# Edge cell-sum products and their read-out moved into the last pair of round 0, with a reordered first pair on VectorE

A Trainium2 kernel in raw Bass, reviewed for correctness before it was run.

## The reference

~~~python
import numpy as np
import jax
import jax.numpy as jnp
def _softmax(x, axis=-1):
    return jax.nn.softmax(x, axis=axis)
def _gelu(x):
    return jax.nn.gelu(x, approximate=True)
def _silu(x):
    return jax.nn.silu(x)
def _sigmoid(x):
    return jax.nn.sigmoid(x)
def _layernorm(x, axis=-1, eps=1e-05):
    m = jnp.mean(x, axis=axis, keepdims=True)
    v = jnp.var(x, axis=axis, keepdims=True)
    return (x - m) / jnp.sqrt(v + eps)
def _scatter_add(tgt, idx, src, axis=0):
    return tgt.at[idx].add(src)
def _segment_sum(src, seg, n):
    return jax.ops.segment_sum(src, seg, n)
kernel_name = 'mk_gnn_ffn_d2_gnn_r32_d45c2d'
def setup_inputs(seed: int=0):
    np.random.seed(seed)
    _w = jnp.asarray
    def _rec_inputs():
        import jax
        import jax.numpy as jnp
        _gk = jax.random.key(seed)
        x = -0.0002928 + 1 * jax.random.normal(jax.random.fold_in(_gk, 1), (256, 512), jnp.float32)
        _s = jax.random.randint(jax.random.fold_in(_gk, 2), (2048,), 0, 256, jnp.int32)
        _d = jax.random.randint(jax.random.fold_in(_gk, 3), (2048,), 0, 256, jnp.int32)
        _loop = jnp.arange(256, dtype=jnp.int32)
        src = jnp.concatenate([_s, _d, _loop])
        dst = jnp.concatenate([_d, _s, _loop])
        _o = jnp.argsort(dst, stable=True)
        src = src[_o]
        dst = dst[_o]
        edge_type_32 = jax.random.randint(jax.random.fold_in(_gk, 13), (4352,), 0, 32, jnp.int32)
        edge_weight1 = jax.random.uniform(jax.random.fold_in(_gk, 14), (4352, 1), jnp.float32, 0.0, 0.999996)
        return (x, src, dst, edge_type_32, edge_weight1)
    x, src, dst, edge_type_32, edge_weight1 = _rec_inputs()
    def _L0_gnn_setup():
        import jax, jax.numpy as jnp
        import numpy as np
        N_NODES = 256
        N_EDGES = 8192
        D_IN = 512
        D_OUT = 512
        key = jax.random.key(seed)
        k1, k2, k3 = jax.random.split(key, 3)
        x = jax.random.normal(k1, (N_NODES, D_IN), dtype=jnp.float32)
        edge_index = jax.random.randint(k2, (2, N_EDGES), 0, N_NODES, dtype=jnp.int64)
        weight = jax.random.normal(k3, (D_IN, D_OUT), dtype=jnp.float32)
        bias = jnp.zeros((D_OUT,), dtype=jnp.float32)
        return {'x': x, 'edge_index': edge_index, 'weight': weight, 'bias': bias}
    _L0_gnn_all = _L0_gnn_setup()
    _L0_gnn_in = {k: v for k, v in _L0_gnn_all.items() if k in ('weight', 'bias')}
    del _L0_gnn_all
    def _L0_ffn_setup():
        import jax, jax.numpy as jnp
        import numpy as np
        DIM = 512
        MOE_DIM = 256
        E = 64
        G = 8
        TOPK_G = 4
        K = 8
        SCALE = 2.5
        CAP = 1024
        def _gate(x2, gate_w, gate_b):
            T = x2.shape[0]
            scores = jax.nn.sigmoid(x2 @ gate_w.T)
            s = (scores + gate_b).reshape(T, G, E // G)
            group_scores = jax.lax.top_k(s, 2)[0].sum(-1)
            top_groups = jax.lax.top_k(group_scores, TOPK_G)[1]
            gmask = jnp.zeros((T, G), bool).at[jnp.arange(T)[:, None], top_groups].set(True)
            s = jnp.where(gmask[..., None], s, -jnp.inf).reshape(T, E)
            idx = jax.lax.top_k(s, K)[1]
            w = jnp.take_along_axis(scores, idx, axis=1)
            w = w / w.sum(-1, keepdims=True) * SCALE
            return (w, idx)
        def _moe_forward(x, gate_w, gate_b, w1, w3, w2):
            shape = x.shape
            x2 = x.reshape(-1, DIM)
            T = x2.shape[0]
            w, idx = _gate(x2, gate_w, gate_b)
            flat_e = idx.reshape(-1)
            oh = (flat_e[:, None] == jnp.arange(E)[None, :]).astype(jnp.int32)
            pos = (jnp.cumsum(oh, axis=0) * oh).sum(-1) - 1
            x_rep = jnp.repeat(x2, K, axis=0)
            xb = jnp.zeros((E, CAP, DIM), x2.dtype).at[flat_e, pos].set(x_rep, mode='drop')
            h = jax.nn.silu(jnp.einsum('ecd,edm->ecm', xb, w1)) * jnp.einsum('ecd,edm->ecm', xb, w3)
            yb = jnp.einsum('ecm,emd->ecd', h, w2)
            y = yb.at[flat_e, pos].get(mode='fill', fill_value=0.0) * w.reshape(-1)[:, None]
            return y.reshape(T, K, DIM).sum(1).reshape(shape)
        key = jax.random.key(seed)
        ks = jax.random.split(key, 6)
        x = jax.random.normal(ks[0], (4, 512, DIM), jnp.float32)
        gate_w = jax.random.normal(ks[1], (E, DIM), jnp.float32) / np.sqrt(DIM).astype(np.float32)
        gate_b = jax.random.normal(ks[2], (E,), jnp.float32) * 0.01
        w1 = jax.random.normal(ks[3], (E, DIM, MOE_DIM), jnp.float32) / np.sqrt(DIM).astype(np.float32)
        w3 = jax.random.normal(ks[4], (E, DIM, MOE_DIM), jnp.float32) / np.sqrt(DIM).astype(np.float32)
        w2 = jax.random.normal(ks[5], (E, MOE_DIM, DIM), jnp.float32) / np.sqrt(MOE_DIM).astype(np.float32)
        return {'x': x, 'gate_w': gate_w, 'gate_b': gate_b, 'w1': w1, 'w3': w3, 'w2': w2}
    _L0_ffn_all = _L0_ffn_setup()
    _L0_ffn_in = {k: v for k, v in _L0_ffn_all.items() if k in ('gate_w', 'gate_b', 'w1', 'w3', 'w2')}
    del _L0_ffn_all
    def _L1_gnn_setup():
        import jax, jax.numpy as jnp
        import numpy as np
        N_NODES = 625
        N_EDGES = 10000
        IN_FEAT = 512
        OUT_FEAT = 512
        NUM_RELS = 32
        NUM_BASES = 8
        key = jax.random.key(seed)
        ks = jax.random.split(key, 8)
        x = jax.random.normal(ks[0], (N_NODES, IN_FEAT), dtype=jnp.float32)
        bases = jax.random.normal(ks[1], (NUM_BASES, IN_FEAT, OUT_FEAT), dtype=jnp.float32) * (1.0 / np.sqrt(IN_FEAT))
        w_comp = jax.random.normal(ks[2], (NUM_RELS, NUM_BASES), dtype=jnp.float32) * (1.0 / np.sqrt(NUM_BASES))
        h_bias = jnp.zeros((OUT_FEAT,), dtype=jnp.float32)
        norm = jax.random.uniform(ks[3], (N_EDGES, 1), dtype=jnp.float32)
        src = jax.random.randint(ks[4], (N_EDGES,), 0, N_NODES, dtype=jnp.int32)
        dst = jax.random.randint(ks[5], (N_EDGES,), 0, N_NODES, dtype=jnp.int32)
        etype = jnp.sort(jax.random.randint(ks[6], (N_EDGES,), 0, NUM_RELS, dtype=jnp.int32))
        return {'x': x, 'bases': bases, 'w_comp': w_comp, 'h_bias': h_bias, 'norm': norm, 'src': src, 'dst': dst, 'etype': etype}
    _L1_gnn_all = _L1_gnn_setup()
    _L1_gnn_in = {k: v for k, v in _L1_gnn_all.items() if k in ('bases', 'w_comp', 'h_bias')}
    del _L1_gnn_all
    def _L1_ffn_setup():
        import jax, jax.numpy as jnp
        import numpy as np
        BINS = jnp.array([-1.5, -1.0, -0.5, 0.0, 0.5, 1.0, 1.5], dtype=jnp.float32)
        N_BINS = BINS.shape[0] + 1
        INDEX = 0
        key = jax.random.key(seed)
        k1, k2 = jax.random.split(key)
        x = jax.random.normal(k1, (8, 128, 512), dtype=jnp.float32)
        W = jax.random.normal(k2, (N_BINS, 512, 512), dtype=jnp.float32) * 0.02
        return {'x': x, 'W': W}
    _L1_ffn_all = _L1_ffn_setup()
    _L1_ffn_in = {k: v for k, v in _L1_ffn_all.items() if k in ('W',)}
    del _L1_ffn_all
    return {'x': x, 'src': src, 'dst': dst, 'edge_type_32': edge_type_32, 'edge_weight1': edge_weight1, 'L0_gnn_weight': _L0_gnn_in['weight'], 'L0_gnn_bias': _L0_gnn_in['bias'], 'L0_ffn_gate_w': _L0_ffn_in['gate_w'], 'L0_ffn_gate_b': _L0_ffn_in['gate_b'], 'L0_ffn_w1': _L0_ffn_in['w1'], 'L0_ffn_w3': _L0_ffn_in['w3'], 'L0_ffn_w2': _L0_ffn_in['w2'], 'L1_gnn_bases': _L1_gnn_in['bases'], 'L1_gnn_w_comp': _L1_gnn_in['w_comp'], 'L1_gnn_h_bias': _L1_gnn_in['h_bias'], 'L1_ffn_W': _L1_ffn_in['W']}
def reference(x, src, dst, edge_type_32, edge_weight1, L0_gnn_weight, L0_gnn_bias, L0_ffn_gate_w, L0_ffn_gate_b, L0_ffn_w1, L0_ffn_w3, L0_ffn_w2, L1_gnn_bases, L1_gnn_w_comp, L1_gnn_h_bias, L1_ffn_W):
    import jax
    import jax.numpy as jnp
    def _L0_gnn_ref(x, edge_index, weight, bias):
        import jax, jax.numpy as jnp
        import numpy as np
        N_NODES = 256
        N_EDGES = 8192
        D_IN = 512
        D_OUT = 512
        n = x.shape[0]
        adj = jnp.zeros((n, n), dtype=x.dtype)
        adj = adj.at[edge_index[0], edge_index[1]].set(1.0)
        adj = adj.at[edge_index[1], edge_index[0]].set(1.0)
        adj = adj + jnp.eye(n, dtype=x.dtype)
        deg = jnp.sum(adj, axis=1)
        dinv = 1.0 / jnp.sqrt(deg)
        adj = adj * dinv[:, None] * dinv[None, :]
        return adj @ (x @ weight) + bias
    def _L0_ffn_ref(x, gate_w, gate_b, w1, w3, w2):
        import jax, jax.numpy as jnp
        import numpy as np
        DIM = 512
        MOE_DIM = 256
        E = 64
        G = 8
        TOPK_G = 4
        K = 8
        SCALE = 2.5
        CAP = 1024
        def _gate(x2, gate_w, gate_b):
            T = x2.shape[0]
            scores = jax.nn.sigmoid(x2 @ gate_w.T)
            s = (scores + gate_b).reshape(T, G, E // G)
            group_scores = jax.lax.top_k(s, 2)[0].sum(-1)
            top_groups = jax.lax.top_k(group_scores, TOPK_G)[1]
            gmask = jnp.zeros((T, G), bool).at[jnp.arange(T)[:, None], top_groups].set(True)
            s = jnp.where(gmask[..., None], s, -jnp.inf).reshape(T, E)
            idx = jax.lax.top_k(s, K)[1]
            w = jnp.take_along_axis(scores, idx, axis=1)
            w = w / w.sum(-1, keepdims=True) * SCALE
            return (w, idx)
        def _moe_forward(x, gate_w, gate_b, w1, w3, w2):
            shape = x.shape
            x2 = x.reshape(-1, DIM)
            T = x2.shape[0]
            w, idx = _gate(x2, gate_w, gate_b)
            flat_e = idx.reshape(-1)
            oh = (flat_e[:, None] == jnp.arange(E)[None, :]).astype(jnp.int32)
            pos = (jnp.cumsum(oh, axis=0) * oh).sum(-1) - 1
            x_rep = jnp.repeat(x2, K, axis=0)
            xb = jnp.zeros((E, CAP, DIM), x2.dtype).at[flat_e, pos].set(x_rep, mode='drop')
            h = jax.nn.silu(jnp.einsum('ecd,edm->ecm', xb, w1)) * jnp.einsum('ecd,edm->ecm', xb, w3)
            yb = jnp.einsum('ecm,emd->ecd', h, w2)
            y = yb.at[flat_e, pos].get(mode='fill', fill_value=0.0) * w.reshape(-1)[:, None]
            return y.reshape(T, K, DIM).sum(1).reshape(shape)
        return _moe_forward(x, gate_w, gate_b, w1, w3, w2)
    def _L1_gnn_ref(x, bases, w_comp, h_bias, norm, src, dst, etype):
        import jax, jax.numpy as jnp
        import numpy as np
        N_NODES = 625
        N_EDGES = 10000
        IN_FEAT = 512
        OUT_FEAT = 512
        NUM_RELS = 32
        NUM_BASES = 8
        n_nodes = x.shape[0]
        weight = jnp.einsum('rb,bio->rio', w_comp, bases)
        h_rel = jnp.einsum('ni,rio->rno', x, weight)
        msg = h_rel[etype, src] * norm
        out = jax.ops.segment_sum(msg, dst, num_segments=n_nodes)
        out = out + h_bias
        return out
    def _L1_ffn_ref(x, W):
        import jax, jax.numpy as jnp
        import numpy as np
        BINS = jnp.array([-1.5, -1.0, -0.5, 0.0, 0.5, 1.0, 1.5], dtype=jnp.float32)
        N_BINS = BINS.shape[0] + 1
        INDEX = 0
        y = x[..., INDEX]
        mem = jnp.sum(y[..., None] > BINS, axis=-1)
        B, T, D = x.shape
        xf = x.reshape(B * T, D)
        memf = mem.reshape(B * T)
        out = jnp.zeros((B * T, W.shape[-1]), dtype=x.dtype)
        for k in range(N_BINS):
            sel = (memf == k)[:, None].astype(x.dtype)
            out = out + sel * (xf @ W[k])
        return out.reshape(B, T, W.shape[-1])
    edge_index = jnp.stack([src, dst])
    x = x + _L0_gnn_ref(_layernorm(x, axis=-1), edge_index, L0_gnn_weight, L0_gnn_bias)
    x = x + _L0_ffn_ref(_layernorm(x, axis=-1)[None], L0_ffn_gate_w, L0_ffn_gate_b, L0_ffn_w1, L0_ffn_w3, L0_ffn_w2)[0]
    x = x + _L1_gnn_ref(_layernorm(x, axis=-1), L1_gnn_bases, L1_gnn_w_comp, L1_gnn_h_bias, edge_weight1, src, dst, edge_type_32)
    x = x + _L1_ffn_ref(_layernorm(x, axis=-1)[None], L1_ffn_W)[0]
    return x
_drawn_inputs = setup_inputs
def setup_inputs(seed=0):
    import zlib
    import numpy as np
    out = dict(_drawn_inputs(seed))
    spreads = {'L0_gnn_bias': (0.0, 0.284), 'L1_gnn_h_bias': (0.0, 0.296)}
    factors = {}
    for name, (base, spread) in spreads.items():
        noise = np.random.default_rng([zlib.crc32(name.encode()), seed]).standard_normal(out[name].shape)
        drawn = base * np.exp(spread * noise) if base else spread * noise
        out[name] = jnp.asarray(drawn.astype(out[name].dtype))
    for name, factor in factors.items():
        out[name] = (out[name] * factor).astype(out[name].dtype)
    return out
~~~

## The kernel before

This version passed the check below.

Parts that the change does not touch are left out, as marked.

~~~python
import concourse.bass as bass
from concourse import mybir
from contextlib import ExitStack
def build(nc, x, src, dst, etype, ew, w0, bias0, gate_w, gate_b, w1, w3, w2, bases, w_comp, bias1, wf, out):
    fp32, bf16, i32, u32 = mybir.dt.float32, mybir.dt.bfloat16, mybir.dt.int32, mybir.dt.uint32
    f32r = mybir.dt.float32r
    ALU = mybir.AluOpType
    ACT = mybir.ActivationFunctionType
    AX = mybir.AxisListType.X
    P = 128
    N, D = x.shape
    T = N // P
    K = D // P
    EDGES = src.shape[0]
    EC = EDGES // P
    E, _, M = w1.shape
    MC = M // P
    R, B = w_comp.shape
    NBIN = wf.shape[0]
    G, TOPG, TOPK, SCALE = 8, 4, 8, 2.5
    GE = E // G
    EPS = 1e-5
    BINS = [-1.5, -1.0, -0.5, 0.0, 0.5, 1.0, 1.5]
    W = 64
    NRING = 4
    PR = 4
    ROUNDS = E // 2 // PR
    EARLY = 2
    EDGE_ROUND = 1
    U = K * D
    NP = E // 2
    NOVMAX = 32
    NEG, TAKEN = -1.0e30, -3.0e30
    CELLS = N * N
    ROWS = CELLS + P
    table = nc.dram_tensor("cell_table", [ROWS, B], fp32, kind="Internal").ap()
    ctx = ExitStack()
    with ctx:
        def sb(name, shape, dt=fp32):
            return ctx.enter_context(nc.sbuf_tensor(name, shape, dt))
        def sem(name):
            return ctx.enter_context(nc.semaphore(name))
# ... lines 43 to 109 left out
        ov_k = sb("ov_k", [P, NOVMAX])
        ov_i = sb("ov_i", [P, NOVMAX + 1], i32)
        bins = sb("bins", [P, NBIN + 1])
        above = sb("above", [P, T, NBIN + 1])
        binm = sb("binm", [P, T, NBIN], bf16)
        NH = EC // 2
        oneh = extra[:, 0:NH * N].bitcast(bf16)
        S1 = oneh[:, 0:NH * N].rearrange("p (c n) -> p c n", n=N)
        D1 = oneh[:, NH * N:2 * NH * N].rearrange("p (c n) -> p c n", n=N)
        eqb = extra[:, EDGES // 2:EDGES].bitcast(bf16).rearrange("p (c q) -> p c q", q=P)
        rel_v = raw[:, 1:4, :].rearrange("p a b -> p (a b)")[0:R, 0:EDGES]
        rel_i = rel_v.bitcast(i32)
        relh = rel_v.bitcast(bf16)[:, 0:EDGES]
        relh_c = relh.rearrange("r (p c) -> r c p", c=EC)
        keyrow = areg[:, :].rearrange("p (c q) -> p c q", q=P)
        eq = extra[:, 0:EDGES // 2].bitcast(bf16).rearrange("p (c q) -> p c q", q=P)
        atab = areg[:, 0:T * N * B].rearrange("p (t d b) -> p t d b", t=T, b=B)
        zero = pa[:, 0:ROWS * B // P // 8]
# ... lines 128 to 140 left out
        hid = pa[:, 512:768]
        coef3 = pa[:, 1280:1280 + 3 * EC * B // 2].bitcast(bf16).rearrange("p (c i b) -> p c i b", c=EC, i=3)
        act13 = pa[:, 768:1280]
        hb = pa[:, 3073:4609].bitcast(bf16).rearrange("p (i t d) -> p i t d", i=3, t=T)
# ... lines 145 to 151 left out
        PT = fr[:, 3840:4352].rearrange("p (u t s) -> p u t s", u=2, t=T)
# ... lines 153 to 161 left out
        ps = ctx.enter_context(nc.psum_tensor("ps", [P, 8, 512], fp32))
# ... lines 163 to 166 left out
        s_two = [sem(f"w2_{i}_loaded") for i in range(NRING)]
        s_zeroset, s_zeroed, s_cellsum, s_scat, s_atab = (sem(n) for n in (
            "zero_set", "table_zeroed", "cell_sums_made", "scattered", "table_loaded"))
        s_const, s_dve, s_pool = sem("constants_made"), sem("dve_chain"), sem("pool_chain")
        s_key, s_onehot, s_keyrow, s_keyrow_sb, s_eq, s_relh = (sem(n) for n in (
            "key_made", "onehots_made", "keyrow_done", "keyrow_copied", "equalities_made", "relation_onehot_made"))
        s_coefps, s_coef, s_csps = sem("coef_product"), sem("coef_made"), sem("cellsum_product")
        s_adj, s_T0, s_T0sb, s_o0, s_h1, s_hT, s_hTsb = (sem(n) for n in (
            "adj_made", "adj_h_product", "adj_h_copied", "gcn_product", "h1_made", "hT_done", "hT_copied"))
        s_gT, s_gTsb, s_logit, s_score, s_sel, s_rank, s_route, s_ovtab = (sem(n) for n in (
            "gateT_done", "gateT_copied", "logits_done", "scores_made", "selected", "ranks_done", "routed", "overflow_listed"))
        s_P, s_xgp, s_xgh, s_xgl, s_PTp, s_PT = (sem(n) for n in (
            "onehot_made", "gather_done", "gathered_hi", "gathered_lo", "PT_product", "PT_copied"))
        s_uhi, s_ulo, s_uused, s_2hi, s_2lo, s_used = (sem(n) for n in (
            "unit_hi", "unit_lo", "units_used", "w2_hi", "w2_lo", "experts_used"))
        s_sg, s_hid, s_T, s_Th, s_Tl, s_gsp, s_gs = (sem(n) for n in (
            "silu_made", "hidden_made", "hidden_transposed", "hiddenT_hi", "hiddenT_lo", "slot_weight_product", "slot_weight"))
        s_yh, s_yl, s_comb, s_padded, s_h1st, s_rest, s_hb, s_ovd = (sem(n) for n in (
            "y_hi", "y_lo", "combined", "padding_zeroed", "thirds_act", "rests_pool", "h_thirds_made", "overflow_diag"))
        s_wcb = sem("wcomp_thirds_made")
# ... lines 187 to 193 left out
        s_ohread, s_y0, s_y0sb, s_lk, s_lkT, s_y0d = (sem(n) for n in (
            "onehots_read", "xw_product", "xw_copied", "links_copied", "links_transposed", "xw_scaled"))
        o_w, o_P, o_xgp, o_xg, o_gs, o_PT, o_up, o_silu, o_hh, o_T, o_Tc, o_down, o_y, o_done = (
            sem("over_" + n) for n in ("loaded", "onehot", "gather", "xg_copied", "slot_weight", "PT_copied", "up",
                                       "silu", "hidden", "transposed", "hiddenT_copied", "down", "y_copied", "done"))
# ... lines 199 to 205 left out
        def _(sp):
# ... lines 207 to 214 left out
            def load_units(q, slot, free=None):
                for i in range(2):
                    if free is not None:
                        sp.wait_ge(s_ulo, 2 * free + 2 * i + 2)
                    load_unit(slot + i, 2 * q + i)
            def load_twos(q, slot, free=None):
                for i in range(2):
                    if free is not None:
                        sp.wait_ge(s_2lo, free + i + 1)
                    load_two(slot + i, 2 * q + i)
# ... lines 225 to 238 left out
            load_twos(NP - 1, 2, free=E - 6)
            sp.wait_ge(s_ovtab, 1)
            nov = sp.value_load(ov_i[0:1, NOVMAX:NOVMAX + 1], min_val=0, max_val=NOVMAX - 1)
            with sp.If(nov > 0):
                with sp.Fori(0, nov) as v:
                    one = bass.ds(sp.value_load(ov_i[0:1, bass.ds(v, 1)], min_val=0, max_val=E - 1), 1)
                    sp.wait_ge(o_done, v + 1)
                    sp.dma_start(extra[:, 0:1024], w1[one].rearrange("a (p k) m -> p (a k m)", k=K)).then_inc(o_w, 16)
                    sp.dma_start(extra[:, 1024:2048], w3[one].rearrange("a (p k) m -> p (a k m)", k=K)).then_inc(o_w, 16)
# ... lines 248 to 261 left out
        def _(pool):
# ... lines 263 to 273 left out
            for i, edge in enumerate(BINS):
                gp.memset(bins[:, i + 1:i + 2], edge)
            link(gp.memset(ones[:, :], 1.0))
            gp.memset(onesb[:, :], 1.0)
            gp.affine_select(out=ident[:, :], in_=ones[:, :], compare_op=ALU.is_equal, fill=0.0, base=0,
                             pattern=[[-1, P]], channel_multiplier=1)
            gp.affine_select(out=before[:, :], in_=ones[:, :], compare_op=ALU.is_gt, fill=0.0, base=0,
                             pattern=[[1, P]], channel_multiplier=-1).then_inc(s_const, 1)
            pool.wait_ge(s_const, 1)
# ... lines 283 to 295 left out
            for c in range(EC):
                if c % 4 == 0:
                    pool.wait_ge(s_keyrow_sb, c // 4 + 1)
                last = gp.tensor_scalar(eq[:, c, :], keyrow[:, c, :], key[:, c:c + 1], None, ALU.is_equal)
            link(last)
            gp.tensor_tensor(eqb, eq, before[:, :].unsqueeze(1).to_broadcast([P, EC, P]),
                             ALU.mult).then_inc(s_eq, 1)
            def two_lo(e, b, slot):
                pool.wait_ge(s_2hi, e + 1)
# ... lines 305 to 307 left out
            pool.wait_ge(s_zeroed, 128)
            pool.wait_ge(s_cellsum, 1)
            link(gp.tensor_scalar(isdup[:, :], dup[:, :], 0.0, None, ALU.is_gt))
            link(gp.tensor_scalar(idxf[:, :], key[:, :], spare[:, 0:1], None, ALU.subtract))
            link(gp.tensor_tensor(idxf[:, :], idxf[:, :], isdup[:, :], ALU.mult))
            link(gp.tensor_tensor(idxf[:, :], key[:, :], idxf[:, :], ALU.subtract))
            link(gp.tensor_copy(idx[:, :], idxf[:, :]))
            def scatter(c, one):
                if not (isinstance(c, int) and c == 0):
                    pool.wait_ge(s_scat, 16 * c)
                gp.tensor_copy(idx_now[:, :], idx[:, one])
                gp.tensor_copy(csum_now[:, :], csum[:, one, :].rearrange("p c b -> p (c b)")).then_inc(s_now, 1)
                pool.wait_ge(s_now, c + 1)
                gp.tensor_tensor(waiter[:, :], spare[:, :], spare[:, :], ALU.add)
                gp.indirect_dma_start(out=table, out_offset=bass.IndirectOffsetOnAxis(ap=idx_now[:, :], axis=0),
                                      in_=csum_now[:, :], in_offset=None, compute_op=ALU.add).then_inc(s_scat, 16)
            for c in range(EARLY):
                scatter(c, slice(c, c + 1))
            with pool.Fori(EDGE_ROUND, ROUNDS - 1) as r:
                for j in range(PR):
                    c = EARLY + (r - EDGE_ROUND) * PR + j
                    two_lo(2 * (r * PR + j), 0, 2 * (j % 2))
                    scatter(c, bass.ds(c, 1))
                    two_lo(2 * (r * PR + j) + 1, 1, 2 * (j % 2) + 1)
            c = EARLY + NP - PR - PR * EDGE_ROUND
            for p in range(NP - PR, NP - 1):
                two_lo(2 * p, 0, 2 * (p % 2))
                scatter(c, slice(c, c + 1))
                c += 1
                two_lo(2 * p + 1, 1, 2 * (p % 2) + 1)
                if p - NP + PR in (0, 1, 2):
                    scatter(c, slice(c, c + 1))
                    c += 1
# ... lines 341 to 358 left out
        def _(act):
# ... lines 360 to 370 left out
            act.wait_ge(s_const, 1)
            sc.activation(den[:, 0:1], ones[:, 0:1], ACT.Sigmoid)
            act.wait_ge(s_T0, 1)
            sc.copy(hT[:, :, :], ps[:, 6:8, :].rearrange("p a (k n) -> p (a k) n", k=2)).then_inc(s_T0sb, 1)
# ... lines 375 to 403 left out
            sc.copy(hb[:, 2], h_r).then_inc(s_hb, 1)
            def early(p, n):
                return isinstance(p, int) and p < n
            def times(e, slot):
                return e // NRING + 1 if isinstance(e, int) else (e - slot) // NRING + 1
            def unit_hi(e, b, slot, fill, half):
                if half == 0:
                    act.wait_ge(s_unit[slot], 32 * (fill + 1))
                    if not early(e, 2):
                        act.wait_ge(s_uused, e - 1)
                c = slice(half * U // 2, (half + 1) * U // 2)
                sc.copy(whi[:, b, c], raw[:, slot, c]).then_inc(s_uhi, 1)
            def two_hi(e, b, slot, fill):
                act.wait_ge(s_two[slot], 16 * (fill + 1))
                if not early(e, 2):
                    act.wait_ge(s_used, e - 1)
                sc.copy(whi[:, b, U:], raw2[:, slot, :]).then_inc(s_2hi, 1)
# ... lines 421 to 426 left out
            def pair(p, j, r, last=False):
                u = j % 2
                at, nxt = 2 * u, 2 * (1 - u)
                fill = r * (PR // 2) + j // 2
                nfill = fill + u
                def cross(i):
                    act.wait_ge(s_uused, 2 * p + i + 1)
                    sc.copy(act13[i * W:(i + 1) * W, :], ps[(1 - i) * W:(2 - i) * W, 2 + i, :]).then_inc(s_cross, 1)
                cross(0)
                if not last:
                    unit_hi(2 * p + 2, 0, nxt, nfill, 0)
                    unit_hi(2 * p + 2, 0, nxt, nfill, 1)
                cross(1)
                if not last:
                    unit_hi(2 * p + 3, 1, nxt + 1, nfill, 0)
                    gathered_hi(p + 1, 1 - u)
                act.wait_ge(s_sum, 2 * p + 2)
                sc.activation(sg, act13[:, 0:M], ACT.Silu).then_inc(s_sg, 1)
                if not last:
                    unit_hi(2 * p + 3, 1, nxt + 1, nfill, 1)
                two_hi(2 * p, 0, at, fill)
                if not early(p, 1):
                    y_hi(p - 1)
                act.wait_ge(s_T, p + 1)
                sc.copy(own_slots(hiT[:, 0]), ps[:, 1, 0:MC * P].rearrange("p (m i s) -> p m i s", m=MC, i=2)).then_inc(s_Th, 1)
                act.wait_ge(s_PTp, p + 1)
                sc.copy(PT[:, u], ps[:, 5, 0:T * P].rearrange("p (t s) -> p t s", t=T)).then_inc(s_PT, 1)
                two_hi(2 * p + 1, 1, at + 1, fill)
            def round_(r, last=False):
                for j in range(PR):
                    pair(r * PR + j, j, r, last and j == PR - 1)
            def cells_hi(b):
                if b >= 2:
# ... lines 460 to 462 left out
            gathered_hi(0, 0)
            sc.activation(sg[:, 0:1], ones[:, 0:1], ACT.Silu)
            round_(0)
            with act.Fori(1, ROUNDS - 1) as r:
# ... lines 467 to 473 left out
            unit_hi_late(E + 1)
            act.wait_ge(s_ovtab, 1)
            nov = act.value_load(ov_i[0:1, NOVMAX:NOVMAX + 1], min_val=0, max_val=NOVMAX - 1)
            act.wait_ge(s_comb, NP)
            with act.If(nov > 0):
# ... lines 479 to 515 left out
        def _(dve):
# ... lines 517 to 536 left out
            def norm_stats(begun=False):
                for t in range(0 if not begun else T, T):
                    link(v_.bn_stats(stats[:, t, :], xcur[:, t, :]))
                for t in range(T):
# ... lines 541 to 554 left out
            def onehots(c, one, j, first=False):
                if not first:
                    dve.wait_ge(s_ohread, c - NH + 1)
                v_.tensor_scalar(S1[:, j, :], iota_n[:, :], srcf[:, one], None, ALU.is_equal)
# ... lines 559 to 643 left out
            link(v_.tensor_scalar(rankm[:, :, :], rankm[:, :, :], -1.0, None, ALU.add))
            def early(p, n):
                return isinstance(p, int) and p < n
            iota_b = iota_w[:, :].unsqueeze(1).to_broadcast([P, 2, W])
            def make_onehots(p, u):
                if not early(p, 2):
                    dve.wait_ge(s_PTp, p - 1)
                for t in range(T):
                    ranks = rankm[:, t, bass.ds(2 * p, 2)].unsqueeze(2).to_broadcast([P, 2, W])
                    last = v_.tensor_tensor(Pb[:, u, t].rearrange("p (i s) -> p i s", i=2), iota_b, ranks, ALU.is_equal)
                last.then_inc(s_P, 1)
            dve.wait_ge(s_zeroed, 128)
            make_onehots(0, 0)
            make_onehots(1, 1)
            unit_lo(1, 1, 1, 1)
            link(v_.tensor_copy(gwb[:, :, :, 0], gw[:, :, :]))
            link(v_.tensor_tensor(gw_r[:, :, :], gw[:, :, :], gwb[:, :, :, 0], ALU.subtract))
            link(v_.tensor_copy(gwb[:, :, :, 1], gw_r[:, :, :]))
            link(v_.tensor_tensor(gw_r[:, :, :], gw_r[:, :, :], gwb[:, :, :, 1], ALU.subtract))
            v_.tensor_copy(gwb[:, :, :, 2], gw_r[:, :, :]).then_inc(s_route, 1)
            v_.tensor_copy(cnt[:, :], ps[:, 5, T * E:T * E + E]).then_inc(s_sel, 1)
            def two_lo(e, b, slot, done):
                dve.wait_ge(s_2hi, e + 1)
                v_.tensor_tensor(wlo[:, b, U:], raw2[:, slot, :], whi[:, b, U:].bitcast(fp32), ALU.subtract).then_inc(done, 1)
            def gathered_lo(p, u):
                dve.wait_ge(s_xgh, p + 1)
                v_.tensor_tensor(xg[:, u, :, 1:3, :], ps[:, 0, :].rearrange("p (k i s) -> p k i s", k=K, i=2),
                                 xg[:, u, :, 0::3, :].bitcast(fp32), ALU.subtract).then_inc(s_xgl, 1)
            def slot_weights(p):
                dve.wait_ge(s_gsp, p + 1)
                for i in range(2):
                    rows = slice(i * W, (i + 1) * W)
                    last = v_.tensor_reduce(gs[rows, :], ps[rows, 1, MC * P + 3 * i:MC * P + 3 * i + 3], AX, ALU.add)
                last.then_inc(s_gs, 1)
            def y_lo(p):
                dve.wait_ge(s_yh, p + 1)
                v_.tensor_tensor(yy[:, 1, :], ps[:, 4, :], yy[:, 0, :].bitcast(fp32), ALU.subtract).then_inc(s_yl, 1)
            def pair(p, j, last=False, twos=False):
                u = j % 2
                at, nxt = 2 * u, 2 * (1 - u)
                def add_parts(i):
                    dve.wait_ge(s_cross, 2 * p + i + 1)
                    rows = slice(i * W, (i + 1) * W)
                    v_.tensor_tensor(act13[rows, :], act13[rows, :], ps[rows, 2 + i, :], ALU.add).then_inc(s_sum, 1)
                add_parts(0)
                if not last:
                    unit_lo(2 * p + 2, 0, nxt, 0)
                    unit_lo(2 * p + 2, 0, nxt, 1)
                add_parts(1)
                dve.wait_ge(s_gs, p + 1)
                dve.wait_ge(s_sg, p + 1)
                v_.scalar_tensor_tensor(out=hid, in0=act13[:, M:2 * M], scalar=gs[:, 0:1], in1=sg,
                                        op0=ALU.mult, op1=ALU.mult).then_inc(s_hid, 1)
                if not last:
                    gathered_lo(p + 1, 1 - u)
                    unit_lo(2 * p + 3, 1, nxt + 1, 0)
                if twos:
                    two_lo(2 * p, 0, at, s_2last if last else s_2lo)
                if not early(p, 1):
                    y_lo(p - 1)
                dve.wait_ge(s_Th, p + 1)
                v_.tensor_tensor(own_slots(hiT[:, 1]), ps[:, 1, 0:MC * P].rearrange("p (m i s) -> p m i s", m=MC, i=2),
                                 own_slots(hiT[:, 0]).bitcast(fp32), ALU.subtract).then_inc(s_Tl, 1)
                if not last:
                    unit_lo(2 * p + 3, 1, nxt + 1, 1)
                    slot_weights(p + 1)
                if twos:
                    two_lo(2 * p + 1, 1, at + 1, s_2last if last else s_2lo)
            def round_(r, last=False):
                for j in range(PR):
                    p = r * PR + j
                    pair(p, j, last and j == PR - 1, twos=early(p, 2) or (last and j == PR - 1))
                    if not (last and j >= PR - 2):
                        make_onehots(p + 2, j % 2)
            def list_windows():
                dve.wait_ge(s_sel, 2)
                link(v_.tensor_scalar(ovc[:, :], cnt[:, :], float(W), None, ALU.is_gt))
                for q in range(2, N // W):
                    link(v_.scalar_tensor_tensor(out=ovc[:, :], in0=cnt[:, :], scalar=float(W * q), in1=ovc[:, :],
                                                 op0=ALU.is_gt, op1=ALU.add))
                link(v_.tensor_tensor_scan(out=oincl[:, :], data0=ones[:, 0:E], data1=ovc[:, :], initial=0.0,
                                           op0=ALU.mult, op1=ALU.add))
                link(v_.tensor_scalar(osel[:, :], oincl[:, :], pidx[:, 0:1], None, ALU.is_le))
                link(v_.tensor_reduce(ov_e[:, :], osel[:, :], AX, ALU.add))
                link(v_.tensor_tensor(osel[:, :], osel[:, :], ovc[:, :], ALU.mult))
                link(v_.tensor_reduce(ov_m[:, :], osel[:, :], AX, ALU.add))
                link(v_.tensor_tensor(ov_m[:, :], pidx[:, :], ov_m[:, :], ALU.subtract))
                link(v_.tensor_scalar(ov_m[:, :], ov_m[:, :], 1.0, float(W), ALU.add, ALU.mult))
                v_.tensor_scalar(ov_d[:, 0:NOVMAX], ident[:, 0:NOVMAX], ov_e[:, 0:1], None, ALU.mult)
                v_.tensor_scalar(ov_d[:, NOVMAX:], ident[:, 0:NOVMAX], ov_m[:, 0:1], None, ALU.mult).then_inc(s_ovd, 1)
                dve.wait_ge(s_coef, 1)
                link(v_.tensor_copy(coef3[:, :, 0, :], coef[:, :, :]))
                link(v_.tensor_tensor(coef[:, :, :], coef[:, :, :], coef3[:, :, 0, :], ALU.subtract))
                link(v_.tensor_copy(coef3[:, :, 1, :], coef[:, :, :]))
                link(v_.tensor_tensor(coef[:, :, :], coef[:, :, :], coef3[:, :, 1, :], ALU.subtract))
                v_.tensor_copy(coef3[:, :, 2, :], coef[:, :, :]).then_inc(s_ovd, 1)
            slot_weights(0)
            gathered_lo(0, 0)
            list_windows()
            round_(0)
            dve.wait_ge(s_csps, 1)
            v_.tensor_copy(dup[:, :], ps[:, 5, EC * B:EC * (B + 1)])
            v_.tensor_copy(csum[:, :, :], ps[:, 5, 0:EC * B].rearrange("p (c b) -> p c b", b=B)).then_inc(s_cellsum, 1)
            o = EC * (B + 1)
            v_.tensor_copy(ov_i[:, 0:NOVMAX], ps[:, 5, o:o + NOVMAX])
            v_.tensor_copy(ov_k[:, :], ps[:, 5, o + NOVMAX:o + 2 * NOVMAX]).then_inc(o_done, 1)
            v_.tensor_copy(ov_i[:, NOVMAX:NOVMAX + 1], oincl[:, E - 1:E]).then_inc(s_ovtab, 1)
            with dve.Fori(EDGE_ROUND, ROUNDS - 1) as r:
                round_(r)
            round_(ROUNDS - 1, last=True)
            def unit_lo_late(e):
                for half in range(2):
                    unit_lo(e, e % 2, e % NRING, half)
            def cells_lo(b):
                dve.wait_ge(s_ahi, b + 1)
                v_.tensor_tensor(cells(wlo, b), atab[:, :, :, b], cells(whi, b).bitcast(fp32), ALU.subtract).then_inc(s_alo, 1)
            unit_lo_late(E)
            y_lo(NP - 1)
            unit_lo_late(E + 1)
            dve.wait_ge(s_ovtab, 1)
            nov = dve.value_load(ov_i[0:1, NOVMAX:NOVMAX + 1], min_val=0, max_val=NOVMAX - 1)
            dve.wait_ge(s_comb, NP)
            with dve.If(nov > 0):
                with dve.Fori(0, nov) as v:
                    e = dve.value_load(ov_i[0:1, bass.ds(v, 1)], min_val=0, max_val=E - 1)
                    for t in range(T):
                        last = v_.scalar_tensor_tensor(
                            out=Pb[:, 0, t, 0:W], in0=rankm[:, t, bass.ds(e, 1)].to_broadcast([P, W]),
                            scalar=ov_k[:, bass.ds(v, 1)], in1=iota_w[:, :], op0=ALU.subtract, op1=ALU.is_equal)
                    last.then_inc(o_P, 1)
                    dve.wait_ge(o_xgp, v + 1)
                    v_.tensor_reduce(gs[0:W, :], ps[0:W, 1, MC * P:MC * P + 3], AX, ALU.add).then_inc(o_gs, 1)
                    dve.wait_ge(o_gs, v + 1)
                    dve.wait_ge(o_silu, v + 1)
                    v_.scalar_tensor_tensor(out=hid[0:W, :], in0=ps[0:W, 2, M:2 * M], scalar=gs[0:W, 0:1], in1=sg[0:W, :],
                                            op0=ALU.mult, op1=ALU.mult).then_inc(o_hh, 1)
                    dve.wait_ge(o_down, v + 1)
                    v_.tensor_copy(yw[0:W, :], ps[0:W, 4, :]).then_inc(o_y, 1)
                    dve.wait_ge(o_done, v + 2)
            dve.wait_ge(s_comb, NP)
            for t in range(T):
# ... lines 785 to 849 left out
        def _(pe):
            mm = nc.tensor.matmul
            tr = nc.tensor.transpose
            def transpose_h(bank, done, ready=None):
                for t in range(T):
                    if ready is not None:
                        pe.wait_ge(ready, t + 1)
                    for k in range(K):
# ... lines 858 to 932 left out
            mm(ps[:, 5, E:2 * E], before[:, :], sel[:, 1, :], start=True, stop=False)
            mm(ps[:, 5, E:2 * E], ones[:, :], sel[:, 0, :], start=False, stop=True)
            mm(ps[:, 5, 2 * E:3 * E], ones[:, :], sel[:, 0, :], start=True, stop=False)
            mm(ps[:, 5, 2 * E:3 * E], ones[:, :], sel[:, 1, :], start=False, stop=True).then_inc(s_rank, 1)
            def split_product(out_, pairs, n, start=True, stop=True):
                for k in range(n):
                    (xh, xl), (wh, wl) = pairs(k)
                    mm(out_, xh, wh, start=start and k == 0, stop=False, skip_group_check=True)
                    mm(out_, xh, wl, start=False, stop=False, skip_group_check=True)
                    last = mm(out_, xl, wh, start=False, stop=stop and k == n - 1, skip_group_check=True)
                return last
            def gather(p, u):
                pe.wait_ge(s_P, p + 1)
                for k in range(K):
                    for i in range(3):
                        for t in range(T):
                            last = mm(ps[:, 0, k * P:(k + 1) * P], hb[:, i, t, k::K], Pb[:, u, t, :],
                                      start=i == 0 and t == 0, stop=i == 2 and t == T - 1)
                last.then_inc(s_xgp, 1)
            def weights(p, u):
                for t in range(T):
                    last = mm(ps[:, 1, MC * P:MC * P + 6], Pb[:, u, t, :],
                              gwb[:, t, bass.ds(2 * p, 2), :].rearrange("p e i -> p (e i)"),
                              start=t == 0, stop=t == T - 1, skip_group_check=True)
                last.then_inc(s_gsp, 1)
            def units(b, half, c):
                return [w[:, b, 0:U].rearrange("p (a k m) -> p a k m", a=2, k=K)[:, :, c, :] for w in (whi, wlo)]
            def up(p, u, i):
                pe.wait_ge(s_ulo, 2 * (2 * p + i) + 2)
                for k in range(K):
                    tokens = xg[:, u, k, 2 * i:2 * i + 2, :].rearrange("p q s -> p (q s)")
                    for part, w in enumerate(units(i, 0, k)):
                        last = mm(ps[:, 2 + i, :], tokens, w, start=k == 0 and part == 0, stop=k == K - 1 and part == 1)
                last.then_inc(s_uused, 1)
            def down(p, i):
                if isinstance(p, int) and p == NP - 1:
                    pe.wait_ge(s_2last, i + 1)
                else:
                    pe.wait_ge(s_2lo, 2 * p + i + 1)
                cols = slice(i * W, i * W + P)
                split_product(ps[:, 4, :], lambda m: ([hiT[:, h_, m, cols] for h_ in range(2)],
                                                      [w[:, i, U + m * D:U + (m + 1) * D] for w in (whi, wlo)]),
                              MC, start=i == 0, stop=i == 1).then_inc(s_used, 1)
            def combine(p, u, start):
                pe.wait_ge(s_yl, p + 1)
                pe.wait_ge(s_PT, p + 1)
                for t in range(T):
                    for h_ in range(2):
                        last = mm(ps[:, 6 + t, :], PT[:, u, t, :], yy[:, h_, :], start=start and h_ == 0, stop=True,
                                  skip_group_check=True)
                last.then_inc(s_comb, 1)
            def round_(r, last=False):
                for j in range(PR):
                    p = r * PR + j
                    u = j % 2
                    first = isinstance(p, int) and p == 0
                    more = not (last and j == PR - 1)
                    pe.wait_ge(s_xgl, p + 1)
                    up(p, u, 0)
                    if not (isinstance(p, int) and p < 2):
                        combine(p - 2, u, isinstance(p, int) and p == 2)
                    up(p, u, 1)
                    if more:
                        gather(p + 1, 1 - u)
                    if not first:
                        pe.wait_ge(s_Tl, p)
                        down(p - 1, 0)
                        down(p - 1, 1)
                    pe.wait_ge(s_hid, p + 1)
                    if more:
                        weights(p + 1, 1 - u)
                    for m in range(MC):
                        last_t = tr(ps[:, 1, m * P:(m + 1) * P], hid[:, m::MC], ident[:, :])
                    last_t.then_inc(s_T, 1)
                    if not first:
                        pe.wait_ge(s_PT, p)
                    for t in range(T):
                        last_t = mm(ps[:, 5, t * P:(t + 1) * P], Pb[:, u, t, :], identb[:, :], start=True, stop=True)
                    last_t.then_inc(s_PTp, 1)
            pe.wait_ge(s_hb, 1)
            gather(0, 0)
            pe.wait_ge(s_route, 1)
            weights(0, 0)
            pe.wait_ge(s_const, 2)
            pe.wait_ge(s_sel, 2)
            round_(0)
            pe.wait_ge(s_eq, 1)
            pe.wait_ge(s_ovd, 2)
            pe.wait_ge(s_PT, PR * EDGE_ROUND)
            for c in range(EC):
                for i in range(3):
                    last = mm(ps[:, 5, c * B:(c + 1) * B], eq[:, c, :], coef3[:, c, i, :], start=i == 0, stop=i == 2)
            for c in range(EC):
                last = mm(ps[:, 5, EC * B + c:EC * B + c + 1], eqb[:, c, :], onesb[:, :], start=True, stop=True)
            o = EC * (B + 1)
            mm(ps[:, 5, o:o + 2 * NOVMAX], ones[:, :], ov_d[:, :], start=True, stop=True).then_inc(s_csps, 1)
            pe.wait_ge(s_cellsum, 1)
            pe.wait_ge(o_done, 1)
            with pe.Fori(EDGE_ROUND, ROUNDS - 1) as r:
                round_(r)
            round_(ROUNDS - 1, last=True)
            combine(NP - 2, NP % 2, False)
            pe.wait_ge(s_Tl, NP)
            down(NP - 1, 0)
            down(NP - 1, 1)
            combine(NP - 1, (NP - 1) % 2, False)
            pe.wait_ge(s_ovtab, 1)
            nov = pe.value_load(ov_i[0:1, NOVMAX:NOVMAX + 1], min_val=0, max_val=NOVMAX - 1)
            with pe.If(nov > 0):
                with pe.Fori(0, nov) as v:
                    one = bass.ds(pe.value_load(ov_i[0:1, bass.ds(v, 1)], min_val=0, max_val=E - 1), 1)
                    pe.wait_ge(o_P, v + 1)
                    for t in range(T):
                        mm(ps[0:W, 5, t * P:(t + 1) * P], Pb[:, 0, t, 0:W], identb[:, :], start=True, stop=True)
                    for t in range(T):
                        mm(ps[0:W, 1, MC * P:MC * P + 3], Pb[:, 0, t, 0:W], gwb[:, t, one, :].rearrange("p e i -> p (e i)"),
                           start=t == 0, stop=t == T - 1, skip_group_check=True)
                    for k in range(K):
                        for i in range(3):
                            for t in range(T):
                                last = mm(ps[:, 0, k * W:(k + 1) * W], hb[:, i, t, k::K], Pb[:, 0, t, 0:W],
                                          start=i == 0 and t == 0, stop=i == 2 and t == T - 1)
                    last.then_inc(o_xgp, 1)
                    pe.wait_ge(o_w, 48 * (v + 1))
                    pe.wait_ge(o_xg, v + 1)
                    w13 = extra[:, 0:U].rearrange("p (a k m) -> p a k m", a=2, k=K)
                    for k in range(K):
                        last = mm(ps[0:W, 2, :], xw[:, k, :], w13[:, :, k, :], start=k == 0, stop=k == K - 1)
                    last.then_inc(o_up, 1)
                    pe.wait_ge(o_hh, v + 1)
                    for m in range(MC):
# ... lines 1064 to 1071 left out
                    for t in range(T):
                        last = mm(ps[:, 6 + t, :], PTw[0:W, t * P:(t + 1) * P], yw[0:W, :], start=False, stop=True,
                                  skip_group_check=True)
                    last.then_inc(o_done, 1)
            def unit_parts(e, k):
                return [w[:, e % 2, k * D:(k + 1) * D] for w in (whi, wlo)]
# ... lines 1078 to 1080 left out
            def first_links_product():
                pe.wait_ge(s_ahi, 1)
                pe.wait_ge(s_alo_first, 1)
                for st in range(T):
                    pe.wait_ge(s_h2hi, st + 1)
                    for k in range(K):
                        for w in (whi, wlo):
                            mm(z_place(0, k), h2s[:, 0, st, k::K], cells(w, 0)[:, st, :], start=st == 0 and w is whi and k % 2 == 0,
                               stop=False, skip_group_check=True)
                for st in range(T):
# ... lines 1091 to 1105 left out
            for b in range(B):
# ... lines 1107 to 1118 left out
                else:
                    mm(ps[:, 0, 0:1], identb[:, :], onesb[:, :], start=True, stop=True).then_inc(s_uused, 1)
            keep_clock_up(20)
            transpose_h(4, s_h3T, ready=s_h3)
# ... lines 1123 to 1130 left out
            for t in range(T):
                for k in range(K):
                    for i, w in enumerate(unit_parts(0, k)):
                        mm(ps[:, 6 + t, :], zz[:, 0, 0, k, t * P:(t + 1) * P], w, start=k == 0 and i == 0, stop=False,
                           skip_group_check=True)
            pe.wait_ge(s_hml_first, 1)
# ... lines 1137 to 1153 left out
_INS = ["x", "src", "dst", "edge_type_32", "edge_weight1", "L0_gnn_weight", "L0_gnn_bias", "L0_ffn_gate_w",
        "L0_ffn_gate_b", "L0_ffn_w1", "L0_ffn_w3", "L0_ffn_w2", "L1_gnn_bases", "L1_gnn_w_comp",
        "L1_gnn_h_bias", "L1_ffn_W"]
def kernel(**inputs):
# ... lines 1158 to 1163 left out
    for name in _INS:
        a = _np.ascontiguousarray(inputs[name])
        arrays[f"in_{name}_dram"] = a
        args.append(nc.dram_tensor(f"in_{name}_dram", a.shape, _mybir.dt.from_np(a.dtype), kind="ExternalInput").ap())
    n, d = arrays["in_x_dram"].shape
    res = nc.dram_tensor("out_0_dram", (n, d), _mybir.dt.float32, kind="ExternalOutput").ap()
# ... lines 1170 to 1173 left out
~~~

## The change

The edge cell sums, duplicate counts and overflow table used to be computed between round 0 and the expert loop, which stalled TensorE and VectorE at that boundary. The change places the products inside pair 3, after the next gather, and the VectorE read-out after the gated hidden product, so the expert pipeline covers them and the scatter can begin earlier. PSUM bank 5 goes from pair 2's transposed one-hot to the edge sums and then to pair 3's transposed one-hot. In pair 0, VectorE also adds the second expert's partial sums between the two halves of the next unit split, so that the SiLU starts sooner.

~~~diff
--- before.py
+++ after.py
@@ -677,8 +677,16 @@
                 last.then_inc(s_gs, 1)
             def y_lo(p):
                 dve.wait_ge(s_yh, p + 1)
                 v_.tensor_tensor(yy[:, 1, :], ps[:, 4, :], yy[:, 0, :].bitcast(fp32), ALU.subtract).then_inc(s_yl, 1)
+            def edge_sums_out():
+                dve.wait_ge(s_csps, 1)
+                v_.tensor_copy(dup[:, :], ps[:, 5, EC * B:EC * (B + 1)])
+                v_.tensor_copy(csum[:, :, :], ps[:, 5, 0:EC * B].rearrange("p (c b) -> p c b", b=B)).then_inc(s_cellsum, 1)
+                o = EC * (B + 1)
+                v_.tensor_copy(ov_i[:, 0:NOVMAX], ps[:, 5, o:o + NOVMAX])
+                v_.tensor_copy(ov_k[:, :], ps[:, 5, o + NOVMAX:o + 2 * NOVMAX]).then_inc(o_done, 1)
+                v_.tensor_copy(ov_i[:, NOVMAX:NOVMAX + 1], oincl[:, E - 1:E]).then_inc(s_ovtab, 1)
             def pair(p, j, last=False, twos=False):
                 u = j % 2
                 at, nxt = 2 * u, 2 * (1 - u)
                 def add_parts(i):
@@ -687,10 +695,14 @@
                     v_.tensor_tensor(act13[rows, :], act13[rows, :], ps[rows, 2 + i, :], ALU.add).then_inc(s_sum, 1)
                 add_parts(0)
                 if not last:
                     unit_lo(2 * p + 2, 0, nxt, 0)
+                if early(p, 1):
+                    add_parts(1)
+                if not last:
                     unit_lo(2 * p + 2, 0, nxt, 1)
-                add_parts(1)
+                if not early(p, 1):
+                    add_parts(1)
                 dve.wait_ge(s_gs, p + 1)
                 dve.wait_ge(s_sg, p + 1)
                 v_.scalar_tensor_tensor(out=hid, in0=act13[:, M:2 * M], scalar=gs[:, 0:1], in1=sg,
                                         op0=ALU.mult, op1=ALU.mult).then_inc(s_hid, 1)
@@ -698,8 +710,10 @@
                     gathered_lo(p + 1, 1 - u)
                     unit_lo(2 * p + 3, 1, nxt + 1, 0)
                 if twos:
                     two_lo(2 * p, 0, at, s_2last if last else s_2lo)
+                if isinstance(p, int) and p == PR * EDGE_ROUND - 1:
+                    edge_sums_out()
                 if not early(p, 1):
                     y_lo(p - 1)
                 dve.wait_ge(s_Th, p + 1)
                 v_.tensor_tensor(own_slots(hiT[:, 1]), ps[:, 1, 0:MC * P].rearrange("p (m i s) -> p m i s", m=MC, i=2),
@@ -740,15 +754,8 @@
             slot_weights(0)
             gathered_lo(0, 0)
             list_windows()
             round_(0)
-            dve.wait_ge(s_csps, 1)
-            v_.tensor_copy(dup[:, :], ps[:, 5, EC * B:EC * (B + 1)])
-            v_.tensor_copy(csum[:, :, :], ps[:, 5, 0:EC * B].rearrange("p (c b) -> p c b", b=B)).then_inc(s_cellsum, 1)
-            o = EC * (B + 1)
-            v_.tensor_copy(ov_i[:, 0:NOVMAX], ps[:, 5, o:o + NOVMAX])
-            v_.tensor_copy(ov_k[:, :], ps[:, 5, o + NOVMAX:o + 2 * NOVMAX]).then_inc(o_done, 1)
-            v_.tensor_copy(ov_i[:, NOVMAX:NOVMAX + 1], oincl[:, E - 1:E]).then_inc(s_ovtab, 1)
             with dve.Fori(EDGE_ROUND, ROUNDS - 1) as r:
                 round_(r)
             round_(ROUNDS - 1, last=True)
             def unit_lo_late(e):
@@ -980,12 +987,24 @@
                     for h_ in range(2):
                         last = mm(ps[:, 6 + t, :], PT[:, u, t, :], yy[:, h_, :], start=start and h_ == 0, stop=True,
                                   skip_group_check=True)
                 last.then_inc(s_comb, 1)
+            def edge_sums():
+                pe.wait_ge(s_eq, 1)
+                pe.wait_ge(s_ovd, 2)
+                pe.wait_ge(s_PT, PR * EDGE_ROUND - 1)
+                for c in range(EC):
+                    for i in range(3):
+                        last = mm(ps[:, 5, c * B:(c + 1) * B], eq[:, c, :], coef3[:, c, i, :], start=i == 0, stop=i == 2)
+                for c in range(EC):
+                    last = mm(ps[:, 5, EC * B + c:EC * B + c + 1], eqb[:, c, :], onesb[:, :], start=True, stop=True)
+                o = EC * (B + 1)
+                mm(ps[:, 5, o:o + 2 * NOVMAX], ones[:, :], ov_d[:, :], start=True, stop=True).then_inc(s_csps, 1)
             def round_(r, last=False):
                 for j in range(PR):
                     p = r * PR + j
                     u = j % 2
+                    edges_now = isinstance(p, int) and p == PR * EDGE_ROUND - 1
                     first = isinstance(p, int) and p == 0
                     more = not (last and j == PR - 1)
                     pe.wait_ge(s_xgl, p + 1)
                     up(p, u, 0)
@@ -993,8 +1012,10 @@
                         combine(p - 2, u, isinstance(p, int) and p == 2)
                     up(p, u, 1)
                     if more:
                         gather(p + 1, 1 - u)
+                    if edges_now:
+                        edge_sums()
                     if not first:
                         pe.wait_ge(s_Tl, p)
                         down(p - 1, 0)
                         down(p - 1, 1)
@@ -1005,8 +1026,11 @@
                         last_t = tr(ps[:, 1, m * P:(m + 1) * P], hid[:, m::MC], ident[:, :])
                     last_t.then_inc(s_T, 1)
                     if not first:
                         pe.wait_ge(s_PT, p)
+                    if edges_now:
+                        pe.wait_ge(s_cellsum, 1)
+                        pe.wait_ge(o_done, 1)
                     for t in range(T):
                         last_t = mm(ps[:, 5, t * P:(t + 1) * P], Pb[:, u, t, :], identb[:, :], start=True, stop=True)
                     last_t.then_inc(s_PTp, 1)
             pe.wait_ge(s_hb, 1)
@@ -1015,20 +1039,8 @@
             weights(0, 0)
             pe.wait_ge(s_const, 2)
             pe.wait_ge(s_sel, 2)
             round_(0)
-            pe.wait_ge(s_eq, 1)
-            pe.wait_ge(s_ovd, 2)
-            pe.wait_ge(s_PT, PR * EDGE_ROUND)
-            for c in range(EC):
-                for i in range(3):
-                    last = mm(ps[:, 5, c * B:(c + 1) * B], eq[:, c, :], coef3[:, c, i, :], start=i == 0, stop=i == 2)
-            for c in range(EC):
-                last = mm(ps[:, 5, EC * B + c:EC * B + c + 1], eqb[:, c, :], onesb[:, :], start=True, stop=True)
-            o = EC * (B + 1)
-            mm(ps[:, 5, o:o + 2 * NOVMAX], ones[:, :], ov_d[:, :], start=True, stop=True).then_inc(s_csps, 1)
-            pe.wait_ge(s_cellsum, 1)
-            pe.wait_ge(o_done, 1)
             with pe.Fori(EDGE_ROUND, ROUNDS - 1) as r:
                 round_(r)
             round_(ROUNDS - 1, last=True)
             combine(NP - 2, NP % 2, False)
~~~

## The check

The check is the build for the chip, then a run in the instruction-level simulator with its race detector on. The run must end, and the outputs must be finite and agree with the reference within bounds. The ways it can end:

A. it passes
B. a data race: two accesses to the same memory (SBUF, PSUM or DRAM) that nothing orders, a PSUM bank conflict among them
C. a semaphore race: a wait that different increments can meet, or an increment or clear that is not ordered with a wait and can change what the wait sees
D. deadlock or hang: instructions wait on each other for ever, whether the build finds the cycle, the simulator stops, or the run times out
E. NaN or inf turns up in an output or on the way
F. wrong values: finite, but they differ from the reference by more than the check allows
G. a read of memory that was never written or still holds another tile's data, or an access out of bounds
H. the build refuses the kernel: no space, an operand or instruction that the hardware rules do not allow, or a check of the builder such as low-precision accumulation
I. the chip stops the program with an error

## The review, before the run

**PSUM bank 5, the main risk.** The edge sums use 34·8 = 272 columns, then 34, then 64, so 370 of 512. Columns 0–255 overlap the one-hot transposes.
- *Pair 2 to edge sums.* ScalarE's `PT` copy increments `s_PT` once per pair. `pe.wait_ge(s_PT, PR * EDGE_ROUND - 1)` waits for 3, so pairs 0, 1 and 2 have been read. The old value 4 would now deadlock, because pair 3's transpose comes later. Three is exact.
- *Earlier readers.* The `cnt` read of bank 5 is covered by `pe.wait_ge(s_sel, 2)` before `round_(0)`.
- *Edge sums to VectorE.* `s_csps` is raised by the last edge matmul, and TensorE finishes in order.
- *VectorE to pair 3.* TensorE waits `s_cellsum` 1 and `o_done` 1 before the next bank 5 write. `o_done` is on the last PSUM read (`ov_k`). ScalarE reads the bank only after `s_PTp` 4. No two engines meet in the bank.
- *Written bits.* Each three-matmul group closes before the next `start=True`, so clearing the bank's bits loses no open sum. The groups around it, `gather` in bank 0 and `down` in bank 4, are in other banks.

**Deadlock, pair 3.**
- TensorE before `edge_sums` needs `s_xgl` 4 and `s_ulo` 14 and 16 (VectorE pair 2), and `s_yl` 2 and `s_PT` 2 for `combine(1)`. It also needs `s_P` 5, from `make_onehots(4)` after VectorE pair 2. None comes from VectorE pair 3.
- `s_eq` precedes every Pool `two_lo`. VectorE makes only e = 0..3 in round 0, so `down(2, 0)`, waiting `s_2lo` 5, already depended on Pool being past `s_eq`. The new wait sits just before it and adds no cycle.
- `s_ovd` 2 comes from `list_windows()`, before `round_(0)`.
- VectorE raises `s_hid` 4 before it blocks on `s_csps`. TensorE's wait for `s_hid` 4 comes after `edge_sums`.
- `y_lo(2)` follows `edge_sums_out()`, and `down(2)` follows `edge_sums()`: the same order on both engines.
- TensorE's `s_cellsum` wait comes after the pair 3 transposes, so ScalarE's `s_T` 4 is not held back. `make_onehots(5)` needs `s_PTp` 4, after the read-out.

**Trips.** `edges_now` and the VectorE test require an integer `p == 3`. The dynamic loop has a non-integer `p` and the last round has 28..31, so each block is emitted once. `s_csps`, `s_cellsum` and `s_ovtab` still get one increment each, and VectorE still gives `o_done` its first.

**Lost barrier before the loop.** TensorE may now enter pair 4 before VectorE finishes pair 3. The steady-state waits cover this. `s_xgl` 5 protects banks 0, 2 and 3. `s_yl` 3 in `combine(2)` protects bank 4 before `down(3)`. `s_hid` 5 follows `slot_weights(4)`, which protects bank 1. Pair 4's transpose waits `s_PT` 4. Pairs 2 and 3 already ran under these waits.

**Pair 0 reorder.** `add_parts(1)` waits `s_cross` 2. ScalarE's `cross(1)` needs `s_uused` 2, from `up(0, 0, 1)`, whose units were split earlier. Nothing there waits for the second half of `unit_lo(2)`. `s_ulo` increments keep their order and `s_sum` still reaches 2. `hid` still follows through `s_sg`.

**Shared SBUF.** `coef3`, `eq`, `eqb` and `ov_d` are read earlier than before, after the same producers. The overflow code reuses `extra` only after `s_ovtab`, which follows `s_csps`. Pool's `two_lo` and scatter order is unchanged, and its early start still waits `s_zeroed` 128 and `s_cellsum`.

**`s_2lo` with two producers.** VectorE's e = 3 precedes Pool's e = 4: ScalarE's `two_hi(4)` follows `s_sum` 6, which VectorE raises after e = 3.

**Numerics and shapes.** The operands, splits and accumulation order are the same.

**Least trust.** The bank 5 handover in pair 3 deserves the least trust, then the unseen declarations of `csum` and `dup`. If either shared storage with something live only to the end of round 0, the earlier write would hurt. No visible buffer fits that description.

Chances: A 90%, B 3%, C 1%, D 3%, E 0.5%, F 1%, G 0.5%, H 0.5%, I 0.5%.

Forecast: A

## The result

The version passed the check.

## Which parts matter

Each of these was run through the same check:

- the change without its part at lines 1009 to 1030 (from `for t in range(T):`) of the kernel before: failed with a data race ("PsumBankConflict: PSUM bank conflict (core 0): PE WRITE(ps) and the earlier DVE READ(ps) both use PSUM bank 5, partitions 0-31, and nothing orders them: the earlier instruction is DVE instruction #268 and engine PE is only synchronized with DVE instructions through #262. Two engines may not access one 2048-byte PSUM bank within the same 32-partition quadrant at the same time, reads included and whether or not their bytes overlap (here partitions 0-127 on DVE and 0-127 on PE): the bank is one single-ported RAM per partition and the hardware does not arbit")

## Why

The change moves one user of PSUM bank 5 into the middle of pair 3. It passes because each change of hands in that bank has its own wait, and because no new wait depends on something that can only happen after it.

**Edge sums to pair 3's transposed one-hot.** `edge_sums()` writes columns 0 to 369 of bank 5, and `edge_sums_out()` reads them on VectorE. TensorE then reuses the bank with `mm(ps[:, 5, t * P:(t + 1) * P], Pb[:, u, t, :], identb[:, :], start=True, stop=True)`. Between the two stand `pe.wait_ge(s_cellsum, 1)` and `pe.wait_ge(o_done, 1)`. The second is raised by the `ov_k` copy, VectorE's last read of the bank there.

TensorE's other waits do not cover these reads. `s_hid` is raised before `edge_sums_out()`, and `s_PT` at 3 speaks of ScalarE's copy for pair 2.

**What the run with a part left out shows.** That part covers two edits: the added `if edges_now:` waits and the removal of the old block after `round_(0)`. Without it the check reports "PE WRITE(ps) and the earlier DVE READ(ps) both use PSUM bank 5", with TensorE synchronized with VectorE only through #262 while the read is #268.

In that version two TensorE writes are unguarded: pair 3's transposes, and the old block's second set of edge products, whose `s_cellsum` and `o_done` waits come after its writes. The message does not say which write it met. Either way, a write of bank 5 goes ahead with no wait on VectorE's read-out.

**Pair 2's one-hot to the edge sums.** ScalarE copies `PT` out of bank 5 once per pair and raises `s_PT`. `pe.wait_ge(s_PT, PR * EDGE_ROUND - 1)` asks for 3, so pairs 0 to 2 are out. The nearest earlier wait, in `combine(1)`, asks for only 2. Keeping the old value 4 would hang: TensorE would wait inside `edge_sums()`, while the fourth increment follows `s_PTp` 4, which TensorE raises later in the same pair. Not run.

**No cycle in pair 3.** TensorE issues `gather(p + 1, 1 - u)` before `edge_sums()`. ScalarE's `gathered_hi(p + 1, 1 - u)` comes before its SiLU, and VectorE's `gathered_lo` comes before `edge_sums_out()`, so both have their gather early. VectorE raises `s_hid` 4 before it waits for `s_csps`, and TensorE waits for `s_hid` 4 only after raising `s_csps`. TensorE's wait for the read-out follows `last_t.then_inc(s_T, 1)`, so ScalarE's next copy is not held back. On Pool, `s_eq` comes before any call of `two_lo`.

**Emitted once.** `isinstance(p, int) and p == PR * EDGE_ROUND - 1` holds only for p = 3. The loop's `p` is not a Python integer, and the last round uses 28 to 31. One increment of `s_csps` meets one wait for 1.

**Pair 0.** `add_parts(1)` moves between the halves of one unit split. It needs `s_cross` 2, which rests on `up(0, 0, 1)` and not on the second half. This edit was not run alone.

**What is not settled.** Whether `s_cellsum` is needed beside `o_done` was not run. Leaving out the `s_PT` wait alone was not run. Nothing shown says whether any expert overflowed on the checked inputs, so the `nov > 0` path may not have been exercised. No timing is shown.

## On a chip

The order of TensorE, ScalarE and VectorE in bank 5 was checked by the simulator's race detector, not by a run on a chip. The Trainium skill's PSUM page says a same-bank, same-quadrant overlap is not arbitrated, raises an error and mostly corrupts colliding reads, so the semaphore waits in the code are the only protection. Nothing shown is a chip run or a measurement of the time saved.

## The review in hindsight

The forecast was right. The deciding step was the trace of bank 5 through its changes of hands, and above all "TensorE waits `s_cellsum` 1 and `o_done` 1 before the next bank 5 write", with `o_done` placed on the last PSUM read. The run without those waits, and with the old block kept, failed with a bank 5 conflict between TensorE and VectorE, and the review had named the bank 5 handover in pair 3 as the place of least trust.

The value 3 for `s_PT`, with the remark that 4 would deadlock, was also worked out from the code.

One gap is real but small. The deadlock section says VectorE raises `s_hid` 4 before it blocks on `s_csps`, but does not trace ScalarE, which feeds `s_hid` through `s_sg`. That chain needs `gather(p + 1, 1 - u)` to come before TensorE's wait for `s_hid` 4, because `gathered_hi(p + 1, 1 - u)` precedes the SiLU. The code has that order, so the conclusion stands.

## What to carry to other kernels

When a producer and its read-out move into a pipelined loop body, list every user of the PSUM bank in the new order and find a wait for each change of hands that covers the last access by the engine that gives the bank up. Here, leaving out the edit that holds the read-out waits (together with the removal of the old block) gave a bank conflict. Disjoint columns are no defence: the Trainium skill's PSUM page counts collisions by bank and 32-partition quadrant. Recompute each wait's number at the new place, since a count that was right after the round can be one too many inside its last pair.
